# LSTM scan kernel: split gate activations, reordered vector work, quarter-chunk transfers, bf16 cross-partition bound for x

A Trainium2 kernel in raw Bass, reviewed for correctness before it was run.

## The reference

~~~python
import numpy as np
import jax
import jax.numpy as jnp
def _softmax(x, axis=-1):
    return jax.nn.softmax(x, axis=axis)
def _gelu(x):
    return jax.nn.gelu(x, approximate=True)
def _silu(x):
    return jax.nn.silu(x)
def _sigmoid(x):
    return jax.nn.sigmoid(x)
def _layernorm(x, axis=-1, eps=1e-05):
    m = jnp.mean(x, axis=axis, keepdims=True)
    v = jnp.var(x, axis=axis, keepdims=True)
    return (x - m) / jnp.sqrt(v + eps)
def _scatter_add(tgt, idx, src, axis=0):
    return tgt.at[idx].add(src)
def _segment_sum(src, seg, n):
    return jax.ops.segment_sum(src, seg, n)
kernel_name = 'mk_cond_resid_d1_seqx_r2_bba3f0'
def setup_inputs(seed: int=0):
    np.random.seed(seed)
    _w = jnp.asarray
    def _rec_inputs():
        import jax
        import jax.numpy as jnp
        _rk = jax.random.key(seed)
        x = -0.000125 + 0.9999 * jax.random.normal(jax.random.fold_in(_rk, 1), (16, 512, 512), jnp.float32)
        _lenS = 512 - jax.random.randint(jax.random.fold_in(_rk, 7), (16,), 0, max(1, 512 // 4) + 1, jnp.int32)
        _lenS2 = 512 - jax.random.randint(jax.random.fold_in(_rk, 8), (16,), 0, max(1, 512 // 4) + 1, jnp.int32)
        cond_1024 = -0.00493535 + 1.00056 * jax.random.normal(jax.random.fold_in(_rk, 11), (16, 512), jnp.float32)
        return (x, cond_1024)
    x, cond_1024 = _rec_inputs()
    def _L0_cond_setup():
        import jax, jax.numpy as jnp
        import numpy as np
        import math
        N, T, D, H = (64, 256, 512, 512)
        key = jax.random.key(seed)
        k1, k2, k3, k4 = jax.random.split(key, 4)
        x = jax.random.normal(k1, (N, T, D), dtype=jnp.float32)
        h0 = jax.random.normal(k2, (N, H), dtype=jnp.float32)
        Wx = jax.random.normal(k3, (D, 4 * H), dtype=jnp.float32) / math.sqrt(D)
        Wh = jax.random.normal(k4, (H, 4 * H), dtype=jnp.float32) / math.sqrt(H)
        b = jnp.zeros((4 * H,), dtype=jnp.float32)
        return {'x': x, 'h0': h0, 'Wx': Wx, 'Wh': Wh, 'b': b}
    _L0_cond_all = _L0_cond_setup()
    _L0_cond_in = {k: v for k, v in _L0_cond_all.items() if k in ('Wx', 'Wh', 'b')}
    del _L0_cond_all
    return {'x': x, 'cond_1024': cond_1024, 'L0_cond_Wx': _L0_cond_in['Wx'], 'L0_cond_Wh': _L0_cond_in['Wh'], 'L0_cond_b': _L0_cond_in['b']}
def reference(x, cond_1024, L0_cond_Wx, L0_cond_Wh, L0_cond_b):
    import jax
    import jax.numpy as jnp
    def _L0_cond_ref(x, h0, Wx, Wh, b):
        import jax, jax.numpy as jnp
        import numpy as np
        import math
        N, T, D, H = (64, 256, 512, 512)
        Hdim = h0.shape[1]
        xW = jnp.einsum('ntd,dg->ntg', x, Wx) + b
        def step(carry, xw_t):
            prev_h, prev_c = carry
            a = xw_t + prev_h @ Wh
            i = jax.nn.sigmoid(a[:, :Hdim])
            f = jax.nn.sigmoid(a[:, Hdim:2 * Hdim])
            o = jax.nn.sigmoid(a[:, 2 * Hdim:3 * Hdim])
            g = jnp.tanh(a[:, 3 * Hdim:])
            next_c = f * prev_c + i * g
            next_h = o * jnp.tanh(next_c)
            return ((next_h, next_c), next_h)
        c0 = jnp.zeros_like(h0)
        _, hs = jax.lax.scan(step, (h0, c0), jnp.swapaxes(xW, 0, 1))
        return jnp.swapaxes(hs, 0, 1)
    x = x + _L0_cond_ref(x, cond_1024, L0_cond_Wx, L0_cond_Wh, L0_cond_b)
    return x
_drawn_inputs = setup_inputs
def setup_inputs(seed=0):
    import zlib
    import numpy as np
    out = dict(_drawn_inputs(seed))
    spreads = {'L0_cond_b': (0.0, 0.1)}
    factors = {}
    for name, (base, spread) in spreads.items():
        noise = np.random.default_rng([zlib.crc32(name.encode()), seed]).standard_normal(out[name].shape)
        drawn = base * np.exp(spread * noise) if base else spread * noise
        out[name] = jnp.asarray(drawn.astype(out[name].dtype))
    for name, factor in factors.items():
        out[name] = (out[name] * factor).astype(out[name].dtype)
    return out
~~~

## The kernel before

This version passed the check below.

~~~python
from contextlib import ExitStack
import concourse.bass as bass
from concourse import mybir
ALU = mybir.AluOpType
ACT = mybir.ActivationFunctionType
AX = mybir.AxisListType
F32 = mybir.dt.float32
F16 = mybir.dt.float16
I32 = mybir.dt.int32
TINY = 2.0 ** -60
G, Q, C, B = 4, 4, 4, 16
NG = 2
CHUNK = 16
QUARTER = 4
QUARTERS = CHUNK // QUARTER
GATE_ORDER = (3, 1, 0, 2)
def lstm_kernel(nc, x, h0, wx, wh, bias, out):
    P, T = out.shape[0], out.shape[1]
    F = C * B
    CHUNKS = T // CHUNK
    HALF = CHUNK // 2
    GL = 256
    assert P == 128 and T % CHUNK == 0 and CHUNKS >= 2 and x.shape[1] == T
    with ExitStack() as ctx:
        def sb(name, shape, dt):
            return ctx.enter_context(nc.sbuf_tensor(name, shape, dt))
        def psum(name, shape, dt):
            return ctx.enter_context(nc.psum_tensor(name, shape, dt))
        def sem(name):
            return ctx.enter_context(nc.semaphore(name))
        w32 = {k: sb(f"{k}32", [128, C, NG * Q, GL], F32) for k in ("wx", "wh")}
        w_high = {k: sb(f"{k}_high", [128, C, NG * Q, GL], F16) for k in ("wx", "wh")}
        w_low = {k: sb(f"{k}_low", [128, C, NG * Q, GL], F16) for k in ("wx", "wh")}
        b_rows = sb("b_rows", [128, NG, GL], F32)
        h0_feat = sb("h0_feat", [128, C, B], F32)
        ones = sb("ones", [128, 128], F32)
        w_tops = sb("w_tops", [128, 2, C], F32)
        tops = sb("tops", [128, 3], F32)
        bounds = sb("bounds", [128, 3], F32)
        exponents = sb("exponents", [128, 3], I32)
        scale_bits = sb("scale_bits", [128, 3], I32)
        inverse_bits = sb("inverse_bits", [128, 3], I32)
        wx_scale, wh_scale, h0_scale = (scale_bits[:, n:n + 1].bitcast(F32) for n in range(3))
        wx_inverse, wh_inverse = (inverse_bits[:, n:n + 1].bitcast(F32) for n in range(2))
        half_scale = sb("half_scale", [128, 2], F32)
        top_scale = sb("top_scale", [128, 1], F32)
        h0_cap = sb("h0_cap", [128, 1], F32)
        factors = sb("factors", [128, 4], F32)
        x_tops = sb("x_tops", [128, 4], F32)
        x_top = sb("x_top", [128, 1], F32)
        x_bound = sb("x_bound", [128, 1], F32)
        x_exponent = sb("x_exponent", [128, 1], I32)
        x_scale_bits = sb("x_scale_bits", [128, 1], I32)
        acc_scale = sb("acc_scale", [128, 1], F32)
        scales = [sb(f"scales{i}", [128, 4], F32) for i in range(2)]
        inverses = [sb(f"inverses{i}", [128, 4], I32) for i in range(2)]
        x_ring = [sb(f"x_ring{i}", [128, CHUNK, F], F32) for i in range(2)]
        x_halves = sb("x_halves", [128, CHUNK, C, 2, B], F16)
        out_ring = [sb(f"out_ring{i}", [128, HALF, F], F32) for i in range(2)]
        h_halves = [sb(f"h_halves{i}", [128, C, 3, B], F16) for i in range(2)]
        h_feat = [sb(f"h_feat{i}", [128, C, B], F32) for i in range(2)]
        turned = [sb(f"turned{n}", [128, 8, 2, B], F32) for n in range(NG)]
        preact = [sb(f"preact{n}", [128, 8, B], F32) for n in range(NG)]
        gates = [[sb(f"gates{p}{n}", [128, 5, 2 * B], F32) for n in range(NG)] for p in range(2)]
        products = [sb(f"products{n}", [128, 2, 2 * B], F32) for n in range(NG)]
        o_gate = [sb(f"o_gate{n}", [128, 2 * B], F32) for n in range(NG)]
        cell_tanh = [sb(f"cell_tanh{n}", [128, 2 * B], F32) for n in range(NG)]
        acc = [[psum(f"acc{p}{n}", [128, 512], F32) for n in range(NG)] for p in range(2)]
        wx_sums = psum("wx_sums", [128, 512], F32)
        wh_sums = psum("wh_sums", [128, 512], F32)
        x_sums = psum("x_sums", [128, 512], F32)
        w_loaded = {k: [sem(f"{k}_loaded{c}") for c in range(C)] for k in ("wx", "wh")}
        b_loaded = sem("b_loaded")
        h0_loaded = sem("h0_loaded")
        x_loaded = [sem(f"x_loaded{i}") for i in range(2)]
        out_free = [sem(f"out_free{i}") for i in range(2)]
        ones_ready = sem("ones_ready")
        zeroed = sem("zeroed")
        dve_setup = sem("dve_setup")
        tops_ready = sem("tops_ready")
        sums_ready = sem("sums_ready")
        wx_scale_ready = sem("wx_scale_ready")
        wh_scale_ready = sem("wh_scale_ready")
        wx_high_done = sem("wx_high_done")
        wh_high_done = sem("wh_high_done")
        wx_low_done = sem("wx_low_done")
        wh_low_done = sem("wh_low_done")
        b_ready = sem("b_ready")
        x_tops_done = sem("x_tops_done")
        x_top_ready = sem("x_top_ready")
        x_sum_ready = sem("x_sum_ready")
        x_scale_ready = sem("x_scale_ready")
        scale_step = sem("scale_step")
        x_high_ready = sem("x_high_ready")
        x_ready = sem("x_ready")
        acc_opened = sem("acc_opened")
        bias_placed = sem("bias_placed")
        acc_ready = sem("acc_ready")
        turned_ready = sem("turned_ready")
        preact_ready = sem("preact_ready")
        gates_ready = sem("gates_ready")
        products_ready = sem("products_ready")
        cell_ready = sem("cell_ready")
        cell_tanh_ready = sem("cell_tanh_ready")
        h_high_ready = sem("h_high_ready")
        h_feat_ready = sem("h_feat_ready")
        h_ready = sem("h_ready")
        out_ready = sem("out_ready")
        block = ctx.enter_context(nc.Block())
        @block.sync
        def _(sp):
            for c in range(C):
                sp.dma_start(w32["wx"][:, c, 0:Q], wx[:, c, 0:Q]).then_inc(w_loaded["wx"][c], 16)
            sp.dma_start(x_ring[0][:], x[:, 0:CHUNK, :]).then_inc(x_loaded[0], 16)
            for c in range(C):
                sp.dma_start(w32["wh"][:, c, 0:Q], wh[:, c, 0:Q]).then_inc(w_loaded["wh"][c], 16)
            sp.dma_start(x_ring[1][:], x[:, CHUNK:2 * CHUNK, :]).then_inc(x_loaded[1], 16)
            for chunk in range(CHUNKS):
                for half in range(2):
                    first = chunk * CHUNK + half * HALF
                    sp.wait_ge(out_ready, first + HALF)
                    sp.dma_start(out[:, first:first + HALF, :], out_ring[half][:]).then_inc(out_free[half], 16)
                if chunk + 2 < CHUNKS:
                    first = (chunk + 2) * CHUNK
                    sp.dma_start(x_ring[chunk % 2][:], x[:, first:first + CHUNK, :]).then_inc(x_loaded[chunk % 2], 16)
            for half in range(2):
                sp.wait_ge(out_free[half], 16 * CHUNKS + 1)
        @block.gpsimd
        def _(pool):
            pool.memset(ones[:], 1.0).then_inc(ones_ready, 1)
            for p in range(2):
                pool.memset(h_halves[p][:], 0.0).then_inc(zeroed, 1)
                for n in range(NG):
                    pool.memset(gates[p][n][:], 0.0).then_inc(zeroed, 1)
            for half in range(2):
                pool.memset(out_ring[half][:], 0.0).then_inc(out_free[half], 1)
        @block.scalar
        def _(act):
            for c in range(C):
                act.dma_start(w32["wx"][:, c, Q:], wx[:, c, Q:]).then_inc(w_loaded["wx"][c], 16)
            act.dma_start(h0_feat[:], h0).then_inc(h0_loaded, 16)
            for c in range(C):
                act.dma_start(w32["wh"][:, c, Q:], wh[:, c, Q:]).then_inc(w_loaded["wh"][c], 16)
            act.dma_start(b_rows[:], bias).then_inc(b_loaded, 16)
            def high_of_w(k, n, c, done):
                act.activation(w_high[k][:, c, :, 0:64], w32[k][:, c, :, 0:64], ACT.Copy, scale=scale_bits[:, n:n + 1].bitcast(F32))
                act.activation(w_high[k][:, c, :, 64:GL], w32[k][:, c, :, 64:GL], ACT.Copy, scale=half_scale[:, n:n + 1])\
                    .then_inc(done, 1)
            act.wait_ge(wx_scale_ready, 1)
            for c in range(C):
                high_of_w("wx", 0, c, wx_high_done)
            def high_of_x(chunk, q):
                steps = slice(QUARTER * q, QUARTER * q + QUARTER)
                act.activation(x_halves[:, steps, :, 0, :], x_ring[chunk % 2][:, steps, :].rearrange("p t (c b) -> p t c b", b=B),
                               ACT.Copy, scale=scales[chunk % 2][:, 0:1]).then_inc(x_high_ready, 1)
            rescale = [act.alloc_register(f"rescale{p}") for p in range(2)]
            b_scale = [act.alloc_register(f"b_scale{p}") for p in range(2)]
            act.wait_ge(wh_scale_ready, 1)
            high_of_w("wh", 1, 0, wh_high_done)
            act.wait_ge(x_loaded[0], 16)
            act.wait_ge(x_scale_ready, 1)
            high_of_x(0, 0)
            high_of_w("wh", 1, 1, wh_high_done)
            high_of_x(0, 1)
            high_of_w("wh", 1, 2, wh_high_done)
            high_of_w("wh", 1, 3, wh_high_done)
            act.reg_load(rescale[0], inverses[0][0:1, 3:4])
            act.reg_load(b_scale[0], scales[0][0:1, 3:4].bitcast(I32))
            def place_bias(t):
                for n in range(NG):
                    act.activation(acc[t % 2][n][:, 0:GL], b_rows[:, n], ACT.Copy, scale=b_scale[t // CHUNK % 2])\
                        .then_inc(bias_placed, 1)
            act.wait_ge(b_ready, 1)
            act.wait_ge(acc_opened, 2 * NG)
            place_bias(0)
            for t in range(T):
                par = t % 2
                chunk, at = divmod(t, CHUNK)
                if t + 1 < T:
                    place_bias(t + 1)
                for n in range(NG):
                    act.wait_ge(preact_ready, NG * t + n + 1)
                    act.activation(gates[par][n][:, 1:5, :], preact[n][:].rearrange("p (g c) b -> p g (c b)", g=G), ACT.Tanh,
                                   scale=rescale[chunk % 2]).then_inc(gates_ready, 1)
                for n in range(NG):
                    act.wait_ge(cell_ready, NG * t + n + 1)
                    act.activation(cell_tanh[n][:], gates[1 - par][n][:, 0, :], ACT.Tanh, scale=0.5)\
                        .then_inc(cell_tanh_ready, 1)
                if at in (0, 1):
                    high_of_x(chunk, at + 2)
                if at in (13, 14) and chunk + 1 < CHUNKS:
                    if at == 13:
                        act.wait_ge(x_loaded[(chunk + 1) % 2], 16 * ((chunk + 1) // 2 + 1))
                        act.wait_ge(x_scale_ready, chunk + 2)
                    high_of_x(chunk + 1, at - 13)
                    if at == 14:
                        act.reg_load(rescale[(chunk + 1) % 2], inverses[(chunk + 1) % 2][0:1, 3:4])
                        act.reg_load(b_scale[(chunk + 1) % 2], scales[(chunk + 1) % 2][0:1, 3:4].bitcast(I32))
        @block.tensor
        def _(pe):
            pe.wait_ge(ones_ready, 1)
            pe.wait_ge(tops_ready, 1)
            pe.matmul(wx_sums[:, 0:1], ones[:], tops[:, 0:1], start=True, stop=True).then_inc(sums_ready, 1)
            pe.wait_ge(x_top_ready, 1)
            pe.matmul(x_sums[:, 0:1], ones[:], x_top[:], start=True, stop=True).then_inc(x_sum_ready, 1)
            pe.wait_ge(tops_ready, 2)
            pe.matmul(wh_sums[:, 1:3], ones[:], tops[:, 1:3], start=True, stop=True).then_inc(sums_ready, 1)
            def input_part(slot, par, n):
                for c in range(C):
                    for w in (w_high["wx"], w_low["wx"]):
                        for j in range(Q):
                            pe.matmul(acc[par][n][32 * j:32 * j + 32, 0:GL], x_halves[:, slot, c], w[:, c, n * Q + j],
                                      start=False, stop=False, skip_group_check=True)
            def recurrent_low(par, n, of):
                for c in of:
                    for j in range(Q):
                        pe.matmul(acc[par][n][32 * j:32 * j + 32, 0:GL], h_halves[1 - par][:, c, 0:2], w_low["wh"][:, c, n * Q + j],
                                  start=False, stop=False, skip_group_check=True)
            def recurrent_high(par, n, of):
                for c in of:
                    for j in range(Q):
                        last = pe.matmul(acc[par][n][32 * j:32 * j + 32, 0:GL], h_halves[1 - par][:, c, 1:3], w_high["wh"][:, c, n * Q + j],
                                         start=False, stop=c == C - 1, skip_group_check=True)
                return last
            pe.wait_ge(wx_low_done, C)
            pe.wait_ge(zeroed, 6)
            for p in range(2):
                for n in range(NG):
                    for j in range(Q):
                        opened = pe.matmul(acc[p][n][32 * j:32 * j + 32, 0:GL], h_halves[0][:, 0, 0:2], w_high["wx"][:, 0, j],
                                           start=True, stop=False, skip_group_check=True)
                    opened.then_inc(acc_opened, 1)
            pe.wait_ge(x_ready, 1)
            for n in range(NG):
                pe.wait_ge(bias_placed, n + 1)
                input_part(0, 0, n)
            pe.wait_ge(wh_low_done, C)
            for t in range(T):
                par = t % 2
                chunk, at = divmod(t, CHUNK)
                pe.wait_ge(h_high_ready, NG * t + 1)
                recurrent_low(par, 0, (0, 1))
                recurrent_low(par, 1, (0, 1))
                pe.wait_ge(h_ready, NG * t + 1)
                recurrent_high(par, 0, (0, 1))
                pe.wait_ge(h_high_ready, NG * t + 2)
                recurrent_low(par, 0, (2, 3))
                pe.wait_ge(h_ready, NG * t + 2)
                recurrent_high(par, 0, (2, 3)).then_inc(acc_ready, 1)
                recurrent_high(par, 1, (0, 1))
                recurrent_low(par, 1, (2, 3))
                recurrent_high(par, 1, (2, 3)).then_inc(acc_ready, 1)
                if at == 9 and chunk + 1 < CHUNKS:
                    pe.wait_ge(x_top_ready, chunk + 2)
                    pe.matmul(x_sums[:, 0:1], ones[:], x_top[:], start=True, stop=True).then_inc(x_sum_ready, 1)
                if t + 1 < T:
                    if (t + 1) % QUARTER == 0:
                        pe.wait_ge(x_ready, (t + 1) // QUARTER + 1)
                    for n in range(NG):
                        pe.wait_ge(bias_placed, NG * (t + 1) + n + 1)
                        input_part((t + 1) % CHUNK, 1 - par, n)
        @block.vector
        def _(dve):
            count = [0]
            def then(ins):
                count[0] += 1
                ins.then_inc(dve_setup, 1)
                dve.wait_ge(dve_setup, count[0])
            def search_w(k, n, c):
                dve.wait_ge(w_loaded[k][c], 32)
                dve.tensor_reduce(w_tops[:, n, c:c + 1], w32[k][:, c], AX.XY, ALU.max, apply_absolute_value=True)\
                    .then_inc(dve_setup, 1)
                count[0] += 1
            def scale_of(sums, a, b):
                then(dve.tensor_scalar(bounds[:, a:b], sums[:, a:b], TINY, None, ALU.max))
                then(dve.tensor_scalar(exponents[:, a:b], bounds[:, a:b].bitcast(I32), 0x7F800000, None, ALU.bitwise_and))
                dve.tensor_scalar(scale_bits[:, a:b], exponents[:, a:b], -1.0, float((127 + 14 + 127) << 23), ALU.mult, ALU.add)
                then(dve.tensor_scalar(inverse_bits[:, a:b], exponents[:, a:b], float(-(14 << 23)), None, ALU.add))
            def low_of_w(k, n, c, high_done, done):
                dve.wait_ge(high_done, c + 1)
                dve.scalar_tensor_tensor(w_low[k][:, c, :, 0:64], w32[k][:, c, :, 0:64], scale_bits[:, n:n + 1].bitcast(F32),
                                         w_high[k][:, c, :, 0:64], ALU.mult, ALU.subtract)
                dve.scalar_tensor_tensor(w_low[k][:, c, :, 64:GL], w32[k][:, c, :, 64:GL], half_scale[:, n:n + 1],
                                         w_high[k][:, c, :, 64:GL], ALU.mult, ALU.subtract).then_inc(done, 1)
            for c in range(C):
                search_w("wx", 0, c)
            dve.wait_ge(dve_setup, count[0])
            dve.tensor_reduce(tops[:, 0:1], w_tops[:, 0], AX.X, ALU.max).then_inc(tops_ready, 1)
            dve.wait_ge(x_loaded[0], 16)
            dve.tensor_reduce(x_top[:], x_ring[0][:], AX.XY, ALU.max, apply_absolute_value=True).then_inc(x_top_ready, 1)
            dve.wait_ge(sums_ready, 1)
            scale_of(wx_sums, 0, 1)
            dve.tensor_scalar(half_scale[:, 0:1], wx_scale, 0.5, None, ALU.mult).then_inc(wx_scale_ready, 1)
            dve.wait_ge(h0_loaded, 16)
            then(dve.tensor_reduce(tops[:, 2:3], h0_feat[:], AX.XY, ALU.max, apply_absolute_value=True))
            dve.wait_ge(wx_scale_ready, 1)
            for c in range(C):
                search_w("wh", 1, c)
            dve.wait_ge(dve_setup, count[0])
            dve.tensor_reduce(tops[:, 1:2], w_tops[:, 1], AX.X, ALU.max).then_inc(tops_ready, 1)
            def x_bound_of():
                dve.tensor_scalar(x_bound[:], x_sums[:, 0:1], TINY, None, ALU.max).then_inc(scale_step, 1)
            def x_exponent_of():
                dve.tensor_scalar(x_exponent[:], x_bound[:].bitcast(I32), 0x7F800000, None, ALU.bitwise_and).then_inc(scale_step, 1)
            def x_scale_of():
                dve.tensor_scalar(x_scale_bits[:], x_exponent[:], -1.0, float((127 + 14 + 127) << 23), ALU.mult, ALU.add)\
                    .then_inc(scale_step, 1)
            def acc_scale_of():
                dve.tensor_scalar(acc_scale[:], x_scale_bits[:].bitcast(F32), wx_scale, top_scale[:], ALU.mult, ALU.min)\
                    .then_inc(scale_step, 1)
            def scales_of(par):
                dve.tensor_scalar(scales[par][:], factors[:], acc_scale[:], None, ALU.mult).then_inc(scale_step, 1)
            def inverses_of(par):
                dve.tensor_scalar(inverses[par][:], scales[par][:].bitcast(I32), -1.0, float(254 << 23), ALU.mult, ALU.add)\
                    .then_inc(x_scale_ready, 1)
            dve.wait_ge(x_sum_ready, 1)
            x_bound_of()
            dve.wait_ge(scale_step, 1)
            x_exponent_of()
            dve.wait_ge(scale_step, 2)
            x_scale_of()
            low_of_w("wx", 0, 0, wx_high_done, wx_low_done)
            dve.wait_ge(sums_ready, 2)
            scale_of(wh_sums, 1, 3)
            dve.tensor_scalar(half_scale[:, 1:2], wh_scale, 0.5, None, ALU.mult).then_inc(wh_scale_ready, 1)
            low_of_w("wx", 0, 1, wx_high_done, wx_low_done)
            dve.tensor_scalar(top_scale[:], wh_scale, 2.0 ** 13, None, ALU.mult)
            dve.tensor_scalar(h0_cap[:], wh_scale, h0_scale, None, ALU.mult)
            dve.tensor_copy(factors[:, 0:1], wx_inverse)
            dve.tensor_scalar(factors[:, 1:2], wh_inverse, 0.5, None, ALU.mult)
            dve.tensor_copy(factors[:, 2:3], wh_inverse)
            then(dve.memset(factors[:, 3:4], 1.0))
            dve.wait_ge(scale_step, 3)
            acc_scale_of()
            dve.wait_ge(scale_step, 4)
            then(dve.tensor_scalar(acc_scale[:], acc_scale[:], h0_cap[:], None, ALU.min))
            scales_of(0)
            dve.wait_ge(scale_step, 5)
            inverses_of(0)
            low_of_w("wx", 0, 2, wx_high_done, wx_low_done)
            low_of_w("wx", 0, 3, wx_high_done, wx_low_done)
            dve.wait_ge(zeroed, 6)
            dve.wait_ge(x_scale_ready, 1)
            dve.tensor_scalar(h_halves[1][:, :, 1, :], h0_feat[:], scales[0][:, 2:3], None, ALU.mult).then_inc(h_high_ready, NG)
            dve.wait_ge(h_high_ready, NG)
            dve.scalar_tensor_tensor(h_halves[1][:, :, 2, :], h0_feat[:], scales[0][:, 2:3], h_halves[1][:, :, 1, :],
                                     ALU.mult, ALU.subtract).then_inc(h_ready, NG)
            dve.wait_ge(b_loaded, 16)
            dve.tensor_scalar(b_rows[:, :, 64:GL], b_rows[:, :, 64:GL], 0.5, None, ALU.mult).then_inc(b_ready, 1)
            def low_of_x(chunk, q):
                steps = slice(QUARTER * q, QUARTER * q + QUARTER)
                halves = x_halves[:, steps].rearrange("p t c s b -> p (t c) s b")
                dve.wait_ge(x_high_ready, QUARTERS * chunk + q + 1)
                dve.scalar_tensor_tensor(halves[:, :, 1, :], x_ring[chunk % 2][:, steps, :].rearrange("p t (c b) -> p (t c) b", b=B),
                                         scales[chunk % 2][:, 0:1], halves[:, :, 0, :], ALU.mult, ALU.subtract).then_inc(x_ready, 1)
            for c in range(C):
                low_of_w("wh", 1, c, wh_high_done, wh_low_done)
                if c < 2:
                    low_of_x(0, c)
            for t in range(T):
                par = t % 2
                chunk, at = divmod(t, CHUNK)
                later = (chunk + 1) % 2
                following = (t + 1) // CHUNK % 2
                nth = [NG * t + n + 1 for n in range(NG)]
                def turn(n):
                    dve.wait_ge(acc_ready, nth[n])
                    dve.transpose(turned[n][:].rearrange("p g s b -> p (g s b)"), acc[par][n][:, 0:GL]).then_inc(turned_ready, 1)
                def add_halves(n):
                    dve.wait_ge(turned_ready, nth[n])
                    dve.tensor_tensor(preact[n][:], turned[n][:, :, 0, :], turned[n][:, :, 1, :], ALU.add).then_inc(preact_ready, 1)
                def gate_products(n):
                    dve.wait_ge(gates_ready, nth[n])
                    dve.scalar_tensor_tensor(products[n][:], gates[par][n][:, 2:4, :], 1.0, gates[par][n][:, 0:2, :],
                                             ALU.add, ALU.mult).then_inc(products_ready, 1)
                def output_gate(n):
                    dve.tensor_scalar(o_gate[n][:], gates[par][n][:, 4, :], 1.0, scales[following][:, 1:2], ALU.add, ALU.mult)
                def new_cell(n):
                    dve.wait_ge(products_ready, nth[n])
                    dve.scalar_tensor_tensor(gates[1 - par][n][:, 0, :], products[n][:, 0, :], 0.5, products[n][:, 1, :],
                                             ALU.mult, ALU.add).then_inc(cell_ready, 1)
                def high_of_h(n):
                    og, ct = (k[n][:].rearrange("p (c b) -> p c b", b=B) for k in (o_gate, cell_tanh))
                    dve.wait_ge(cell_tanh_ready, nth[n])
                    dve.tensor_tensor(h_halves[par][:, 2 * n:2 * n + 2, 1, :], og, ct, ALU.mult).then_inc(h_high_ready, 1)
                def full_h(n):
                    og, ct = (k[n][:].rearrange("p (c b) -> p c b", b=B) for k in (o_gate, cell_tanh))
                    dve.tensor_tensor(h_feat[par][:, 2 * n:2 * n + 2, :], og, ct, ALU.mult).then_inc(h_feat_ready, 1)
                def low_of_h(n):
                    cs = slice(2 * n, 2 * n + 2)
                    dve.wait_ge(h_feat_ready, nth[n])
                    dve.tensor_tensor(h_halves[par][:, cs, 2, :], h_feat[par][:, cs, :], h_halves[par][:, cs, 1, :], ALU.subtract)\
                        .then_inc(h_ready, 1)
                turn(0)
                add_halves(0)
                turn(1)
                add_halves(1)
                gate_products(0)
                output_gate(0)
                new_cell(0)
                gate_products(1)
                output_gate(1)
                high_of_h(0)
                new_cell(1)
                full_h(0)
                low_of_h(0)
                high_of_h(1)
                full_h(1)
                low_of_h(1)
                half, slot = divmod(at, HALF)
                if slot == 0:
                    dve.wait_ge(out_free[half], 16 * chunk + 1)
                dve.scalar_tensor_tensor(out_ring[half][:, slot, :], h_feat[par][:].rearrange("p c b -> p (c b)"),
                                         inverses[following][:, 2:3].bitcast(F32), x_ring[chunk % 2][:, at, :],
                                         ALU.mult, ALU.add).then_inc(out_ready, 1)
                if at in (1, 2):
                    low_of_x(chunk, at + 1)
                if chunk + 1 == CHUNKS:
                    continue
                if at in (3, 4, 5, 6):
                    if at == 3:
                        dve.wait_ge(x_loaded[later], 16 * ((chunk + 1) // 2 + 1))
                    q = at - 3
                    dve.tensor_reduce(x_tops[:, q:q + 1], x_ring[later][:, QUARTER * q:QUARTER * q + QUARTER, :], AX.XY, ALU.max,
                                      apply_absolute_value=True).then_inc(x_tops_done, 1)
                elif at == 8:
                    dve.wait_ge(x_tops_done, QUARTERS * (chunk + 1))
                    dve.tensor_reduce(x_top[:], x_tops[:], AX.X, ALU.max).then_inc(x_top_ready, 1)
                elif at == 10:
                    dve.wait_ge(x_sum_ready, chunk + 2)
                    x_bound_of()
                elif at == 11:
                    dve.wait_ge(scale_step, 5 * chunk + 6)
                    x_exponent_of()
                    dve.wait_ge(scale_step, 5 * chunk + 7)
                    x_scale_of()
                elif at == 12:
                    dve.wait_ge(scale_step, 5 * chunk + 8)
                    acc_scale_of()
                    dve.wait_ge(scale_step, 5 * chunk + 9)
                    scales_of(later)
                elif at == 13:
                    dve.wait_ge(scale_step, 5 * chunk + 10)
                    inverses_of(later)
                elif at in (14, 15):
                    low_of_x(chunk + 1, at - 14)
def kernel(**inputs):
    import numpy as np
    from concourse import bacc
    from concourse.bass_utils import run_bass_kernel_spmd
    nc = bacc.Bacc("TRN2", target_bir_lowering=False, num_devices=1)
    x = np.asarray(inputs["x"])
    T = x.shape[1]
    def features_first(a):
        return a.reshape(B, -1, Q, C, 32).transpose(2, 4, 1, 3, 0).reshape(128, -1, C * B)
    def weight_tiles(w):
        w = w.reshape(Q, C, 32, G, Q, NG, 2, 32)[:, :, :, GATE_ORDER]
        return w.transpose(0, 2, 1, 5, 4, 3, 6, 7).reshape(128, C, NG * Q, 256)
    def bias_rows(b):
        rows = np.zeros((Q, 2, B, NG, 256), b.dtype)
        rows[:, 0] = b.reshape(G, Q, NG, 2, 32)[list(GATE_ORDER)].transpose(1, 2, 0, 3, 4).reshape(Q, 1, NG, 256)
        return rows.reshape(128, NG, 256)
    laid = {
        "x": features_first(x),
        "h0": features_first(np.asarray(inputs["cond_1024"])[:, None]).reshape(128, C, B),
        "wx": weight_tiles(np.asarray(inputs["L0_cond_Wx"])),
        "wh": weight_tiles(np.asarray(inputs["L0_cond_Wh"])),
        "b": bias_rows(np.asarray(inputs["L0_cond_b"])),
    }
    arrays, args = {}, []
    for name, a in laid.items():
        a = np.ascontiguousarray(a)
        arrays[f"in_{name}"] = a
        args.append(nc.dram_tensor(f"in_{name}", a.shape, mybir.dt.from_np(a.dtype), kind="ExternalInput").ap())
    args.append(nc.dram_tensor("out_0", (128, T, C * B), F32, kind="ExternalOutput").ap())
    lstm_kernel(nc, *args)
    r = run_bass_kernel_spmd(nc, [arrays], core_ids=[0])
    y = np.asarray(r.results[0]["out_0"])
    return np.ascontiguousarray(y.reshape(Q, 32, T, C, B).transpose(4, 2, 0, 3, 1).reshape(B, T, Q * C * 32))
~~~

## The change

The change shortens the per-step critical path. The activation of the output gate is separated from the three gates the cell needs, so the cell update can start earlier, and the Vector engine's order is rearranged around that. Input loads and output stores now move in quarter chunks behind the recurrence. The cross-partition sum that bounds x becomes a bf16 matmul, issued after the input part of its step, and the steps that compute the next chunk's scales are spread more evenly.

~~~diff
--- before.py
+++ after.py
@@ -5,8 +5,9 @@
 ACT = mybir.ActivationFunctionType
 AX = mybir.AxisListType
 F32 = mybir.dt.float32
 F16 = mybir.dt.float16
+BF16 = mybir.dt.bfloat16
 I32 = mybir.dt.int32
 TINY = 2.0 ** -60
 G, Q, C, B = 4, 4, 4, 16
 NG = 2
@@ -33,8 +34,9 @@
         w_low = {k: sb(f"{k}_low", [128, C, NG * Q, GL], F16) for k in ("wx", "wh")}
         b_rows = sb("b_rows", [128, NG, GL], F32)
         h0_feat = sb("h0_feat", [128, C, B], F32)
         ones = sb("ones", [128, 128], F32)
+        ones_16 = sb("ones_16", [128, 128], BF16)
         w_tops = sb("w_tops", [128, 2, C], F32)
         tops = sb("tops", [128, 3], F32)
         bounds = sb("bounds", [128, 3], F32)
         exponents = sb("exponents", [128, 3], I32)
@@ -46,9 +48,9 @@
         top_scale = sb("top_scale", [128, 1], F32)
         h0_cap = sb("h0_cap", [128, 1], F32)
         factors = sb("factors", [128, 4], F32)
         x_tops = sb("x_tops", [128, 4], F32)
-        x_top = sb("x_top", [128, 1], F32)
+        x_top = sb("x_top", [128, 1], BF16)
         x_bound = sb("x_bound", [128, 1], F32)
         x_exponent = sb("x_exponent", [128, 1], I32)
         x_scale_bits = sb("x_scale_bits", [128, 1], I32)
         acc_scale = sb("acc_scale", [128, 1], F32)
@@ -98,8 +100,10 @@
         acc_ready = sem("acc_ready")
         turned_ready = sem("turned_ready")
         preact_ready = sem("preact_ready")
         gates_ready = sem("gates_ready")
+        o_ready = sem("o_ready")
+        o_gate_ready = sem("o_gate_ready")
         products_ready = sem("products_ready")
         cell_ready = sem("cell_ready")
         cell_tanh_ready = sem("cell_tanh_ready")
         h_high_ready = sem("h_high_ready")
@@ -114,21 +118,22 @@
             sp.dma_start(x_ring[0][:], x[:, 0:CHUNK, :]).then_inc(x_loaded[0], 16)
             for c in range(C):
                 sp.dma_start(w32["wh"][:, c, 0:Q], wh[:, c, 0:Q]).then_inc(w_loaded["wh"][c], 16)
             sp.dma_start(x_ring[1][:], x[:, CHUNK:2 * CHUNK, :]).then_inc(x_loaded[1], 16)
-            for chunk in range(CHUNKS):
-                for half in range(2):
-                    first = chunk * CHUNK + half * HALF
-                    sp.wait_ge(out_ready, first + HALF)
-                    sp.dma_start(out[:, first:first + HALF, :], out_ring[half][:]).then_inc(out_free[half], 16)
+            for first in range(0, T, QUARTER):
+                chunk, at = divmod(first, CHUNK)
+                half, slot = divmod(at, HALF)
+                sp.wait_ge(out_ready, first + QUARTER)
+                sp.dma_start(out[:, first:first + QUARTER, :], out_ring[half][:, slot:slot + QUARTER]).then_inc(out_free[half], 16)
                 if chunk + 2 < CHUNKS:
-                    first = (chunk + 2) * CHUNK
-                    sp.dma_start(x_ring[chunk % 2][:], x[:, first:first + CHUNK, :]).then_inc(x_loaded[chunk % 2], 16)
+                    sp.dma_start(x_ring[chunk % 2][:, at:at + QUARTER], x[:, first + 2 * CHUNK:first + 2 * CHUNK + QUARTER, :])\
+                        .then_inc(x_loaded[chunk % 2], 16)
             for half in range(2):
-                sp.wait_ge(out_free[half], 16 * CHUNKS + 1)
+                sp.wait_ge(out_free[half], 32 * CHUNKS + 1)
         @block.gpsimd
         def _(pool):
             pool.memset(ones[:], 1.0).then_inc(ones_ready, 1)
+            pool.memset(ones_16[:], 1.0).then_inc(ones_ready, 1)
             for p in range(2):
                 pool.memset(h_halves[p][:], 0.0).then_inc(zeroed, 1)
                 for n in range(NG):
                     pool.memset(gates[p][n][:], 0.0).then_inc(zeroed, 1)
@@ -177,33 +182,42 @@
                 par = t % 2
                 chunk, at = divmod(t, CHUNK)
                 if t + 1 < T:
                     place_bias(t + 1)
-                for n in range(NG):
+                def three_gates(n):
                     act.wait_ge(preact_ready, NG * t + n + 1)
-                    act.activation(gates[par][n][:, 1:5, :], preact[n][:].rearrange("p (g c) b -> p g (c b)", g=G), ACT.Tanh,
+                    act.activation(gates[par][n][:, 1:4, :], preact[n][:, 0:6].rearrange("p (g c) b -> p g (c b)", c=2), ACT.Tanh,
                                    scale=rescale[chunk % 2]).then_inc(gates_ready, 1)
-                for n in range(NG):
+                def last_gate(n):
+                    act.activation(gates[par][n][:, 4, :], preact[n][:, 6:8].rearrange("p c b -> p (c b)"), ACT.Tanh,
+                                   scale=rescale[chunk % 2]).then_inc(o_ready, 1)
+                def tanh_of_cell(n):
                     act.wait_ge(cell_ready, NG * t + n + 1)
                     act.activation(cell_tanh[n][:], gates[1 - par][n][:, 0, :], ACT.Tanh, scale=0.5)\
                         .then_inc(cell_tanh_ready, 1)
+                three_gates(0)
+                last_gate(0)
+                three_gates(1)
+                tanh_of_cell(0)
+                last_gate(1)
+                tanh_of_cell(1)
                 if at in (0, 1):
                     high_of_x(chunk, at + 2)
                 if at in (13, 14) and chunk + 1 < CHUNKS:
                     if at == 13:
-                        act.wait_ge(x_loaded[(chunk + 1) % 2], 16 * ((chunk + 1) // 2 + 1))
+                        act.wait_ge(x_loaded[(chunk + 1) % 2], 16 + 16 * QUARTERS * ((chunk + 1) // 2))
                         act.wait_ge(x_scale_ready, chunk + 2)
                     high_of_x(chunk + 1, at - 13)
                     if at == 14:
                         act.reg_load(rescale[(chunk + 1) % 2], inverses[(chunk + 1) % 2][0:1, 3:4])
                         act.reg_load(b_scale[(chunk + 1) % 2], scales[(chunk + 1) % 2][0:1, 3:4].bitcast(I32))
         @block.tensor
         def _(pe):
-            pe.wait_ge(ones_ready, 1)
+            pe.wait_ge(ones_ready, 2)
             pe.wait_ge(tops_ready, 1)
             pe.matmul(wx_sums[:, 0:1], ones[:], tops[:, 0:1], start=True, stop=True).then_inc(sums_ready, 1)
             pe.wait_ge(x_top_ready, 1)
-            pe.matmul(x_sums[:, 0:1], ones[:], x_top[:], start=True, stop=True).then_inc(x_sum_ready, 1)
+            pe.matmul(x_sums[:, 0:1], ones_16[:], x_top[:], start=True, stop=True).then_inc(x_sum_ready, 1)
             pe.wait_ge(tops_ready, 2)
             pe.matmul(wh_sums[:, 1:3], ones[:], tops[:, 1:3], start=True, stop=True).then_inc(sums_ready, 1)
             def input_part(slot, par, n):
                 for c in range(C):
@@ -249,17 +263,17 @@
                 recurrent_high(par, 0, (2, 3)).then_inc(acc_ready, 1)
                 recurrent_high(par, 1, (0, 1))
                 recurrent_low(par, 1, (2, 3))
                 recurrent_high(par, 1, (2, 3)).then_inc(acc_ready, 1)
-                if at == 9 and chunk + 1 < CHUNKS:
-                    pe.wait_ge(x_top_ready, chunk + 2)
-                    pe.matmul(x_sums[:, 0:1], ones[:], x_top[:], start=True, stop=True).then_inc(x_sum_ready, 1)
                 if t + 1 < T:
                     if (t + 1) % QUARTER == 0:
                         pe.wait_ge(x_ready, (t + 1) // QUARTER + 1)
                     for n in range(NG):
                         pe.wait_ge(bias_placed, NG * (t + 1) + n + 1)
                         input_part((t + 1) % CHUNK, 1 - par, n)
+                if at == 8 and chunk + 1 < CHUNKS:
+                    pe.wait_ge(x_top_ready, chunk + 2)
+                    pe.matmul(x_sums[:, 0:1], ones_16[:], x_top[:], start=True, stop=True).then_inc(x_sum_ready, 1)
         @block.vector
         def _(dve):
             count = [0]
             def then(ins):
@@ -373,15 +387,18 @@
                     dve.wait_ge(gates_ready, nth[n])
                     dve.scalar_tensor_tensor(products[n][:], gates[par][n][:, 2:4, :], 1.0, gates[par][n][:, 0:2, :],
                                              ALU.add, ALU.mult).then_inc(products_ready, 1)
                 def output_gate(n):
-                    dve.tensor_scalar(o_gate[n][:], gates[par][n][:, 4, :], 1.0, scales[following][:, 1:2], ALU.add, ALU.mult)
+                    dve.wait_ge(o_ready, nth[n])
+                    dve.tensor_scalar(o_gate[n][:], gates[par][n][:, 4, :], 1.0, scales[following][:, 1:2], ALU.add, ALU.mult)\
+                        .then_inc(o_gate_ready, 1)
                 def new_cell(n):
                     dve.wait_ge(products_ready, nth[n])
                     dve.scalar_tensor_tensor(gates[1 - par][n][:, 0, :], products[n][:, 0, :], 0.5, products[n][:, 1, :],
                                              ALU.mult, ALU.add).then_inc(cell_ready, 1)
                 def high_of_h(n):
                     og, ct = (k[n][:].rearrange("p (c b) -> p c b", b=B) for k in (o_gate, cell_tanh))
+                    dve.wait_ge(o_gate_ready, nth[n])
                     dve.wait_ge(cell_tanh_ready, nth[n])
                     dve.tensor_tensor(h_halves[par][:, 2 * n:2 * n + 2, 1, :], og, ct, ALU.mult).then_inc(h_high_ready, 1)
                 def full_h(n):
                     og, ct = (k[n][:].rearrange("p (c b) -> p c b", b=B) for k in (o_gate, cell_tanh))
@@ -393,24 +410,24 @@
                         .then_inc(h_ready, 1)
                 turn(0)
                 add_halves(0)
                 turn(1)
+                gate_products(0)
                 add_halves(1)
-                gate_products(0)
+                new_cell(0)
                 output_gate(0)
-                new_cell(0)
                 gate_products(1)
-                output_gate(1)
                 high_of_h(0)
                 new_cell(1)
                 full_h(0)
+                output_gate(1)
                 low_of_h(0)
                 high_of_h(1)
                 full_h(1)
                 low_of_h(1)
                 half, slot = divmod(at, HALF)
                 if slot == 0:
-                    dve.wait_ge(out_free[half], 16 * chunk + 1)
+                    dve.wait_ge(out_free[half], 32 * chunk + 1)
                 dve.scalar_tensor_tensor(out_ring[half][:, slot, :], h_feat[par][:].rearrange("p c b -> p (c b)"),
                                          inverses[following][:, 2:3].bitcast(F32), x_ring[chunk % 2][:, at, :],
                                          ALU.mult, ALU.add).then_inc(out_ready, 1)
                 if at in (1, 2):
@@ -418,26 +435,27 @@
                 if chunk + 1 == CHUNKS:
                     continue
                 if at in (3, 4, 5, 6):
                     if at == 3:
-                        dve.wait_ge(x_loaded[later], 16 * ((chunk + 1) // 2 + 1))
+                        dve.wait_ge(x_loaded[later], 16 + 16 * QUARTERS * ((chunk + 1) // 2))
                     q = at - 3
                     dve.tensor_reduce(x_tops[:, q:q + 1], x_ring[later][:, QUARTER * q:QUARTER * q + QUARTER, :], AX.XY, ALU.max,
                                       apply_absolute_value=True).then_inc(x_tops_done, 1)
-                elif at == 8:
+                elif at == 7:
                     dve.wait_ge(x_tops_done, QUARTERS * (chunk + 1))
                     dve.tensor_reduce(x_top[:], x_tops[:], AX.X, ALU.max).then_inc(x_top_ready, 1)
-                elif at == 10:
+                elif at == 9:
                     dve.wait_ge(x_sum_ready, chunk + 2)
                     x_bound_of()
-                elif at == 11:
+                elif at == 10:
                     dve.wait_ge(scale_step, 5 * chunk + 6)
                     x_exponent_of()
                     dve.wait_ge(scale_step, 5 * chunk + 7)
                     x_scale_of()
-                elif at == 12:
+                elif at == 11:
                     dve.wait_ge(scale_step, 5 * chunk + 8)
                     acc_scale_of()
+                elif at == 12:
                     dve.wait_ge(scale_step, 5 * chunk + 9)
                     scales_of(later)
                 elif at == 13:
                     dve.wait_ge(scale_step, 5 * chunk + 10)
~~~

## The check

The check is the build for the chip, then a run in the instruction-level simulator with its race detector on. The run must end, and the outputs must be finite and agree with the reference within bounds. The ways it can end:

A. it passes
B. a data race: two accesses to the same memory (SBUF, PSUM or DRAM) that nothing orders, a PSUM bank conflict among them
C. a semaphore race: a wait that different increments can meet, or an increment or clear that is not ordered with a wait and can change what the wait sees
D. deadlock or hang: instructions wait on each other for ever, whether the build finds the cycle, the simulator stops, or the run times out
E. NaN or inf turns up in an output or on the way
F. wrong values: finite, but they differ from the reference by more than the check allows
G. a read of memory that was never written or still holds another tile's data, or an access out of bounds
H. the build refuses the kernel: no space, an operand or instruction that the hardware rules do not allow, or a check of the builder such as low-precision accumulation
I. the chip stops the program with an error

## The review, before the run

**Gate split.** `GATE_ORDER` puts g, f, i, o in slots 1 to 4.
- `three_gates` fills slots 1:4 from `preact[:, 0:6]`, shape [128, 3, 32] on both sides. `gate_products` reads only slots 0:4, so `gates_ready` is enough for it.
- Slot 4 comes from `preact[:, 6:8]`, and `output_gate` waits `o_ready` at `nth[n]`.
- `gates_ready`, `o_ready` and `cell_tanh_ready` each rise once per (t, n), in order n = 0, 1. This matches `NG * t + n + 1`.

**Reuse of `preact`.** `last_gate(n)` is now the last reader. `add_halves(n)` of step t+1 follows `output_gate(n)` of step t, which waited for `o_ready`. Safe.

**`o_gate`.** It is now written after `new_cell(0)`, so the old ordering through `cell_ready` and `cell_tanh_ready` no longer covers it. `dve.wait_ge(o_gate_ready, nth[n])` in `high_of_h` replaces that ordering. Its next write follows the `h_feat_ready` wait in `low_of_h`, which covers the reads in `high_of_h` and `full_h`.

**Cell slot.** `new_cell(t)` reaches `gate_products(t+1)` through ACT's tanh and the `cell_tanh_ready` wait. Slot 4 being written while slots 0:4 are read is disjoint bytes.

**Deadlock between DVE and ACT.**
- `three_gates(1)` needs `add_halves(1)`, which needs only `gates_ready` for n = 0 before it.
- `tanh_of_cell(0)` needs `new_cell(0)`, which DVE issues before any wait on `o_ready`.
- `last_gate(1)` precedes `tanh_of_cell(1)`, and `new_cell(1)` precedes `output_gate(1)`. No cycle.

**`out_free`.** Each half gets two stores per chunk, 32 counts, plus 1 from the memset.
- At slot 0 of chunk c only 2c stores have been issued on that half. `32 * chunk + 1` is therefore the full total, and no partial count of a later store can meet it.
- The final wait is 32·32 + 1 = 1025, which is reached.
- A store of slots 0:4 reads them while DVE writes the other four slots, and a store of slots 4:8 reads them while DVE writes the other half.

**`x_loaded`.** The first load gives 16 and each later chunk gives 4·16.
- For chunk 2 the wait is 80; for chunk 31 it is 16 + 64·15 = 976. Both equal everything issued so far.
- The next load into that ring needs `out_ready` from step 3 of the following chunk, after both the DVE and the ACT waits.

**Reuse of `x_ring`.** Quarter q is overwritten after the outputs of its four steps.
- `high_of_x` and `low_of_x` for quarters 2 and 3 finish at steps 0 to 2. Quarters 0 and 1 finish in the previous chunk or in setup.
- ACT's read reaches SP through `x_high_ready`, then DVE, then `out_ready`.
- The last index is 476 + 32 + 4 = 512, inside x.

**Scale chain.**
- `x_tops` is complete at step 6 and `x_top` is written at step 7. PE multiplies at the end of step 8 and DVE reads `x_sums` at step 9, after `x_sum_ready >= chunk + 2`.
- `scale_step` goes 5c+6 (step 9), 5c+7 and 5c+8 (step 10), 5c+9 (step 11), 5c+10 (step 12). Every wait matches.
- `scales[later]` is written at step 12 and first needed by ACT at step 13. `output_gate` uses it only at step 15.

**PSUM.** `x_sums` keeps a bank of its own, and seven banks are used in all. `place_bias(t+1)` still follows the wait on both preacts of t-1, so the bank has been read out.

**bf16 bound.** `ones_16` and `x_top` are both bf16, so the matmul does not mix fp32 with a 16-bit operand. PE waits for `ones_ready` 2.
- Rounding moves each partition maximum by under 1 percent. The sum of 128 maxima stays far above the true maximum, so fp16 cannot overflow.
- A flipped exponent only changes a power of two that every later factor uses consistently.

**Space.** SBUF use is about 155 KiB per partition, with about 48 semaphores.

**Least trusted place.** The least trusted place is `tensor_reduce` writing the bf16 `x_top`. A builder rule on low-precision reductions could object. A maximum accumulates no rounding, so the rule should not apply. The 2-byte tensor also relies on the allocator aligning the fp32 `x_bound` that follows it.

Chances: A 0.85, B 0.03, C 0.02, D 0.02, E 0.005, F 0.02, G 0.005, H 0.045, I 0.005.

Forecast: A

## The result

The version passed the check. It also gave the right result on a Trainium2 chip.

## Which parts matter

Each of these was run through the same check:

- the change without its part at lines 189 to 201 (from `if at in (0, 1):`) of the kernel before: failed with a data race ("RaceCondition: Single-core race (core 0) / READ(ones_16) without proper synchronization with prior op WRITE(ones_16) which is Pool instruction #6, but this READ is only synchronized with Pool instructions through #5. / Prior Instruction I-443 :  PL Memset out=[dt.bfloat16@ones_16_set:[[128, 128], [1, 128]]] mode=Const constant=16256  update:S[ones_ready]++1")
- the change without its part at lines 205 to 377 (from `pe.matmul(x_sums[:, 0:1], ones[:], x_top[:], start=True, stop=True).th`) of the kernel before: was refused by the build ("AssertionError: matmul: lhsT has dtype dt.float32 and rhs dt.bfloat16; when either input is float32 or float32r both must have the same dtype (the compiler back end fails NEFF generation with NCC_IBIR034 "Mixing of 32-bit and non-32-bit Matmult inputs not supported"); tensor_copy one operand into a tile of the other's dtype /   line 492, in kernel: lstm_kernel(nc, *args) /   line 213, in lstm_kernel: @block.tensor")

## Why

The change holds because each ordering it removed has a replacement, and each count it moved was recomputed. The check passed. The runs with a part left out decide two places.

**The second ones tile.** `ones_16` gets its own memset on the Pool queue, which also raises `ones_ready`. The first `x_sums` matmul reads it, and only `pe.wait_ge(ones_ready, 2)` covers that write. With the wait left at 1, the detector reported `READ(ones_16) without proper synchronization`.

**Operand dtypes.** `x_top` became bf16, so both `x_sums` matmuls need `ones_16[:]`. With `ones[:]` kept, the build refused: `when either input is float32 or float32r both must have the same dtype`.

**The output gate.** Before, `output_gate(0)` stood ahead of `new_cell(0)`, and the path through `cell_ready` and `cell_tanh_ready` came back after it. Now `output_gate(0)` follows `new_cell(0)`, so that path no longer covers the write of `o_gate`. `dve.wait_ge(o_gate_ready, nth[n])` in `high_of_h` takes its place. Slot 4 of `gates` is guarded by `dve.wait_ge(o_ready, nth[n])`, because `gates_ready` now covers only slots 1 to 3. Dropping either wait would leave a read behind an unordered write (not run).

**No cycle between ACT and DVE.** ACT issues `three_gates(1)` before `tanh_of_cell(0)`. Within a step DVE reaches `add_halves(1)` with `gates_ready` for n = 0 as its only wait on ACT, and issues `new_cell(0)` before its first `o_ready` wait. Each wait between these two engines in a step is met by work that the other queue reaches first.

**Output ring.** With T = 512 there are 32 chunks, and each half gets two stores per chunk, or 32 counts. At slot 0 of chunk c, `32 * chunk + 1` equals every count that can have been issued on that half by then. The final wait is 1025. The old factor of 16 would let DVE write slots whose store may be in flight (not run).

**Input ring.** The first load of each ring gives 16, and every later chunk gives 64. The wait for chunk 2 is 80 and the wait for chunk 31 is 976, in both cases all that has been issued. A quarter is reloaded only after `sp.wait_ge(out_ready, first + QUARTER)`, when its last reader, the residual add, has finished.

**The bound chain.** `x_top` is written at step 7, PE multiplies at the end of step 8, and DVE reads `x_sums` at step 9. DVE already needs `acc_ready` of step 9, which PE issues after that matmul, so `x_sum_ready` cannot stall the loop.

**Numerics.** The scale applied to x is at most 2^(14 − e), where e is the exponent of the summed maxima. Any |x| is at most that sum, which is below 2^(e+1), so scaled x stays below 2^15 apart from bf16 rounding under 1 percent. The fp16 limit is 65504, almost twice that. The `scales` and their `inverses` derive from the same `acc_scale`, while `factors` does not depend on x, so a flipped exponent changes only a power of two.

**What the runs do not settle.** Both reports speak of the bf16 sum. The first left-out part starts where the new gate calls are inserted and also reverted ACT's `x_loaded` wait. The second also put the later `x_sums` matmul back at step 9 and undid the edits inside `output_gate`, though not the new wait in `high_of_h`. Those pieces were therefore not tested alone. Their safety rests on the trace above and on the clean pass.

## On a chip

This version also gave the right result on a Trainium2 chip, as the result states, but how many runs and what inputs that covered is not shown. The Trainium skill's DMA page says a partial count on a semaphore shared by DMAs in flight does not tell which bytes have landed, so timing on a chip could expose a loose count. Here the code waits for the full total issued at each such wait.

## The review in hindsight

The review forecast A and was right. A central step, though no run tested it alone, was to notice that moving `output_gate` behind `new_cell` removed an implied order, and then to find its replacement: "`dve.wait_ge(o_gate_ready, nth[n])` in `high_of_h` replaces that ordering." The lines "PE waits for `ones_ready` 2" and "the matmul does not mix fp32 with a 16-bit operand" name the two conditions that the runs with parts left out show to be necessary.

Its largest doubt, `tensor_reduce` into the bf16 `x_top`, was answered by the build, which accepted it.

One argument was looser than it needed to be. "The sum of 128 maxima stays far above the true maximum" leans on how x is spread over the partitions. The code gives a bound however x is spread: the scale targets at most 2^14, the exponent mask loses at most a factor of two, and 2^15 plus rounding is still well under the fp16 limit.

## What to carry to other kernels

When an instruction moves behind another in its queue, list the waits that used to cover its output and check that each reader is still covered by some wait. When a second producer joins a semaphore, recheck the count of every wait that must cover it; here a wait left at 1 of 2 was a data race. When one matmul operand changes from fp32 to a 16-bit dtype, change the other at every call, since the build refuses the mix. When a transfer is split, recompute the waits and, where nothing orders the later transfers behind the counted ones, check that each equals all that can have been issued on its semaphore by then, because partial counts of DMAs in flight do not say which bytes have landed.
